# A change to a kernel

A Trainium2 kernel in raw Bass. Each change is traced through the code before it is run; then its result is given, and at the end why.

## The inputs

From the reference program:

~~~python
kernel_name = 'mk_recurrent_d2_jaxref_r8_80c78b'
~~~

The reference program's inputs, by name, type and shape:

~~~text
L0_attn_x: float32 [1, 1024, 256]
L0_attn_Wq: float32 [256, 256]
L0_attn_bq: float32 [256]
L0_attn_Wk: float32 [256, 256]
L0_attn_bk: float32 [256]
L0_attn_Wv: float32 [256, 256]
L0_attn_bv: float32 [256]
L0_attn_Wo: float32 [256, 256]
L0_attn_bo: float32 [256]
L0_ffn_wq_gate: int32 [704, 256]
L0_ffn_s_gate: float32 [704]
L0_ffn_wq_up: int32 [704, 256]
L0_ffn_s_up: float32 [704]
L0_ffn_wq_down: int32 [256, 704]
L0_ffn_s_down: float32 [256]
L1_attn_Wq: float32 [256, 2048]
L1_attn_Wk: float32 [256, 512]
L1_attn_Wv: float32 [256, 512]
L1_attn_Wo: float32 [2048, 256]
L1_ffn_Wr: float32 [8, 256]
L1_ffn_Wg: float32 [8, 176, 256]
L1_ffn_Wu: float32 [8, 176, 256]
L1_ffn_Wd: float32 [8, 256, 176]
L1_ffn_Wsg: float32 [352, 256]
L1_ffn_Wsu: float32 [352, 256]
L1_ffn_Wsd: float32 [256, 352]
~~~

## The kernel

This version passes the check below. Parts that the changes do not touch are left out, as marked.

~~~python
from contextlib import ExitStack
import numpy as np
import concourse.bass as bass
from concourse import mybir
F32, F32R = mybir.dt.float32, mybir.dt.float32r
F16, BF16, I32 = mybir.dt.float16, mybir.dt.bfloat16, mybir.dt.int32
ALU = mybir.AluOpType
ACT = mybir.ActivationFunctionType
AX = mybir.AxisListType
P = 128
T = 1024
D = 256
NT = T // P
NK = D // P
HALF = 512
NC = T // HALF
# ... lines 17 to 24 left out
KV1, GH1, DH1 = 4, 4, 128
# ... lines 26 to 31 left out
GWCOLS1 = NK * (GH1 * P + P + P)
def chunks_of(i):
    return (i * P + P + HALF - 1) // HALF
def chunks_before(units, tile_of):
    before = [0]
    for u in range(units):
        before.append(before[-1] + chunks_of(tile_of(u)))
# ... lines 39 to 51 left out
    def sem(self, name):
        return self.stack.enter_context(self.nc.semaphore(self.tag + name))
class Count:
    def __init__(self, sem, per):
        self.sem, self.per = sem, per
    def prime(self, eng):
        eng.sem_inc(self.sem, self.per)
    def at(self, g, n):
        return g * self.per + (self.per + n)
def f32(ap):
    return ap.bitcast(F32)
# ... lines 63 to 70 left out
def layer_norm(nc, tag, x_tok, xn_hi, xn_lo, ident, loads, side_jobs=None):
    with Scope(nc, tag) as s:
# ... lines 73 to 82 left out
        sd_done, norm_done = s.sem("ln_sd_done"), s.sem("ln_norm_done")
        xT_ready, hi_done, lo_done = s.sem("ln_xT_ready"), s.sem("ln_hi_done"), s.sem("ln_lo_done")
        with nc.Block() as block:
# ... lines 86 to 95 left out
            def _(dve):
# ... lines 97 to 108 left out
                dve.tensor_tensor(y[:, 1, :], y[:, 0, :], y[:, 0, :], ALU.mult).then_inc(small_done, 1)
                dve.wait_ge(small_done, 3)
                dve.tensor_tensor(y[:, 2, :], y[:, 1, :], ve[:, :], ALU.mult).then_inc(small_done, 1)
                dve.wait_ge(small_done, 4)
                dve.tensor_scalar(y[:, 1, :], y[:, 2, :], -0.5, 1.5, ALU.mult, ALU.add)\
                   .then_inc(small_done, 1)
                dve.wait_ge(small_done, 5)
                dve.tensor_tensor(rstd[:, :], y[:, 0, :], y[:, 1, :], ALU.mult).then_inc(small_done, 1)
                dve.wait_ge(small_done, 6)
                for t in range(NT):
                    dve.tensor_scalar(xn[:, t, :], x_tok[:, t, :], mv[:, t, 0:1], rstd[:, t:t + 1],
                                      ALU.subtract, ALU.mult).then_inc(norm_done, 1)
# ... lines 121 to 129 left out
            def _(pe):
                if loads:
                    pe.wait_ge(loaded, 16 * len(loads))
                for t in range(NT):
                    pe.wait_ge(norm_done, t + 1)
# ... lines 135 to 147 left out
def project0(nc, xn_hi, xn_lo, w_hi, w_lo, bias, rope_c, rope_s, ident, qT, kT, v3):
    QK = 2 * H0 * DH0
    with Scope(nc) as s:
# ... lines 151 to 164 left out
        with nc.Block() as block:
# ... lines 166 to 190 left out
            def _(dve):
                for t in range(NT):
# ... lines 193 to 204 left out
                    def table(tab, lo):
                        v = tab[:, t, :, lo::2] if lo is not None else tab[:, t, :, :]
                        n = DH0 // 2 if lo is not None else DH0
                        return v.unsqueeze(2).broadcast_to([P, 2, H0, n])
                    dve.tensor_tensor(y1, x, table(rope_c, None), ALU.mult).then_inc(rope_step, 1)
                    dve.tensor_tensor(y2[:, :, :, 0::2], x[:, :, :, 1::2], table(rope_s, 0),
                                      ALU.mult).then_inc(rope_step, 1)
                    dve.tensor_tensor(y2[:, :, :, 1::2], x[:, :, :, 0::2], table(rope_s, 1),
                                      ALU.mult).then_inc(rope_step, 1)
                    dve.wait_ge(rope_step, 4 * t + 3)
                    dve.tensor_tensor(rot[:, t % 2, :], t1[:, :], t2[:, :], ALU.add).then_inc(rope_step, 1)
                    for a, z in enumerate((zq, zk)):
                        r = rot[:, t % 2, a * D:a * D + D].rearrange("p (h d) -> p h d", h=H0)\
                            .unsqueeze(2).broadcast_to([P, H0, 2, DH0])
# ... lines 219 to 239 left out
            def _(act):
                for t in range(NT + 1):
                    if t < NT:
# ... lines 243 to 245 left out
                        for a, z in enumerate((zq, zk)):
                            r = rot[:, t % 2, a * D:a * D + D].rearrange("p (h d) -> p h d", h=H0)\
                                .unsqueeze(2).broadcast_to([P, H0, 2, DH0])
# ... lines 249 to 257 left out
def attention0(nc, qT, kT, v3, ident, ident_bf, mask, att):
    PER = 2 * NT * GH0
    tile_of = lambda u: u // GH0 % NT
    before = chunks_before(PER, tile_of)
    CH = before[-1]
    RING = 3
    with Scope(nc) as s:
# ... lines 265 to 267 left out
        prob = s.sb("a0_prob", [P, RING, T], F32)
# ... lines 269 to 272 left out
        rinv = s.sb("a0_rinv", [P, 2, GH0], F32)
# ... lines 274 to 277 left out
        zeroed = s.sem("a0_zeroed")
        staged = [s.sem(f"a0_staged{b}") for b in range(2)]
        scores_ready, max_done, exp_done = s.sem("a0_scores_ready"), s.sem("a0_max_done"), s.sem("a0_exp_done")
        pT_ready, hi_done, lo_done = s.sem("a0_pT_ready"), s.sem("a0_hi_done"), s.sem("a0_lo_done")
        o_ready, o_taken, rinv_done, out_done = (s.sem("a0_o_ready"), s.sem("a0_o_taken"),
                                                 s.sem("a0_rinv_done"), s.sem("a0_out_done"))
        NSTAGE = 2 * (GH0 // 2) + 1 + 1
        with nc.Block() as block:
            @block.sync
            def _(sp):
                sp.wait_ge(zeroed, 4)
# ... lines 289 to 306 left out
            def _(pool):
                for b in range(2):
                    for e in range(2):
                        rows = slice(64 - 64 * e, 128 - 64 * e)
                        pool.memset(f32(qs[b][rows, e::2, :]), 0.0).then_inc(zeroed, 1)
            @block.tensor
            def _(pe):
                with pe.Fori(0, 2, 1) as g:
                    for step in range(PER + 5):
                        if step < PER:
                            u = step
                            i, h, b = tile_of(u), u % GH0, u // (PER // 2)
# ... lines 319 to 321 left out
                            if u >= 2:
                                pe.wait_ge(exp_done, g * PER + (u - 1))
# ... lines 324 to 330 left out
                        if 3 <= step < PER + 3:
                            u = step - 3
                            i = tile_of(u)
                            pe.wait_ge(exp_done, g * PER + (u + 1))
                            for c in range(chunks_of(i)):
# ... lines 336 to 339 left out
                                for j in js:
                                    last = pe.transpose(X[m % 2][:, (j % 4) * P:(j % 4) * P + P],
                                                        prob[:, u % RING, j * P:j * P + P], ident[:, :])
                                last.then_inc(pT_ready, 1)
                        if step >= 5:
                            u = step - 5
                            i, h, b = tile_of(u), u % GH0, u // (PER // 2)
# ... lines 347 to 360 left out
            def _(act):
                with act.Fori(0, 2, 1) as g:
                    for step in range(PER + 3):
                        if 1 <= step < PER + 1:
                            u = step - 1
                            i = tile_of(u)
# ... lines 367 to 370 left out
                            act.activation(prob[:, u % RING, 0:n], S[u % 2][:, 0:n], ACT.Exp,
                                           bias=neg_max[:, u % 8:u % 8 + 1],
                                           accum_out=sums[:, u // GH0 % 4, u % GH0:u % GH0 + 1])\
                               .then_inc(exp_done, 1)
                        if step >= 3:
                            u = step - 3
                            i = tile_of(u)
# ... lines 378 to 387 left out
            def _(dve):
                with dve.Fori(0, 2, 1) as g:
                    for step in range(PER + 9):
                        if step < PER:
                            u = step
                            n = (tile_of(u) + 1) * P
# ... lines 394 to 396 left out
                        if 3 <= step < PER + 3:
                            u = step - 3
                            i = tile_of(u)
# ... lines 400 to 408 left out
                        if step >= 9 and step % GH0 == 1:
# ... lines 410 to 413 left out
                            dve.reciprocal(rinv[:, r % 2, :], sums[:, r % 4, :]).then_inc(rinv_done, 1)
# ... lines 415 to 418 left out
                            dve.wait_ge(rinv_done, g * done + (r + 1))
                            dve.wait_ge(o_taken, g * done + (r + 1))
                            dve.tensor_tensor(
# ... lines 422 to 424 left out
                                rinv[:, r % 2, :].unsqueeze(2).broadcast_to([P, GH0, DH0]),
                                ALU.mult).then_inc(out_done, 1)
def project_out0(nc, att, wo_hi, wo_lo, bo, ident, sT):
    with Scope(nc) as s:
# ... lines 429 to 431 left out
        acc = [s.ps(f"o0_acc{c}", [P, 2 * HALF]) for c in range(NC)]
        aT_ready, hi_done, lo_done, y_ready, y_done = (
            s.sem("o0_aT_ready"), s.sem("o0_hi_done"), s.sem("o0_lo_done"), s.sem("o0_y_ready"), s.sem("o0_y_done"))
        with nc.Block() as block:
            @block.tensor
            def _(pe):
# ... lines 438 to 443 left out
                for c in range(NC):
                    pe.wait_ge(lo_done, NK * (c + 1))
                    sl = slice(c * HALF, c * HALF + HALF)
                    for m in range(NK):
                        three_pass(pe, acc[c][:, m * HALF:m * HALF + HALF],
                                   [(wo_hi[:, k, m * P:m * P + P], wo_lo[:, k, m * P:m * P + P],
# ... lines 450 to 461 left out
            def _(dve):
# ... lines 463 to 471 left out
                for c in range(NC):
                    for m in range(NK):
                        n += 1
                        dve.wait_ge(y_ready, n)
                        dve.tensor_scalar(sT[:, m, c * HALF:c * HALF + HALF],
                                          acc[c][:, m * HALF:m * HALF + HALF],
                                          bo[:, m:m + 1], None, ALU.add).then_inc(y_done, 1)
def gated_ffn(nc, tag, tiles, weights, cols, offset, scales, down_scale, xn_hi, xn_lo, gate_hi, gT,
              side_loads=None, side_jobs=None):
    routed = gate_hi is not None
    with Scope(nc) as s:
# ... lines 483 to 495 left out
        acc = [s.ps(f"{tag}_acc{c}", [P, HALF]) for c in range(NK * NC)]
# ... lines 497 to 504 left out
        zeroed, opened, all_down, g_done = (s.sem(f"{tag}_zeroed"), s.sem(f"{tag}_opened"),
                                            s.sem(f"{tag}_all_down"), s.sem(f"{tag}_g_done"))
        NL = 2 if scales is not None else 1
        passes = tiles // 2
        half = lambda c: slice(c * HALF, c * HALF + HALF)
        def w(t, part, k):
            at = (part * NK + k) * P
            return t[:, at:at + P]
        def down(pe, b, stop):
            for c in range(NC):
                for m in range(NK):
                    cut = slice(m * P, m * P + P)
                    last = three_pass(pe, acc[m * NC + c][:, :],
# ... lines 518 to 520 left out
        with nc.Block() as block:
            @block.sync
            def _(sp):
                sp.dma_start(raw[0][:, :], weights[0, :, :]).then_inc(loaded[0], 16)
                if scales is not None:
# ... lines 526 to 528 left out
                with sp.Fori(0, passes, 1) as g:
                    for b in range(2):
                        n = 1 - b
                        sp.wait_ge(wd_lo_done[n].sem, wd_lo_done[n].at(g, b))
                        sp.dma_start(raw[n][:, :], weights[g * 2 + (b + 1), :, :]).then_inc(loaded[n], 16)
                        if scales is not None:
                            sp.wait_ge(h_done[n].sem, h_done[n].at(g, NC * b))
                            sp.dma_start(sc[n][:, :], scales[g * 2 + (b + 1), :, :]).then_inc(loaded[n], 16)
            @block.gpsimd
            def _(pool):
                for t in (h_hi, h_lo, wd_hi, wd_lo):
                    pool.memset(f32(t[1][:, :]), 0.0).then_inc(zeroed, 1)
# ... lines 541 to 543 left out
            def _(pe):
                pe.wait_ge(zeroed, 4)
                for b in range(2):
                    down_done[b].prime(pe)
                for a in acc:
# ... lines 549 to 551 left out
                with pe.Fori(0, passes, 1) as g:
                    for b in range(2):
# ... lines 554 to 559 left out
                        for c in range(NC):
                            pe.wait_ge(h_done[1 - b].sem, h_done[1 - b].at(g, c + 1 if b else 0))
# ... lines 562 to 570 left out
                        pe.wait_ge(wd_lo_done[1 - b].sem, wd_lo_done[1 - b].at(g, b))
                        pe.wait_ge(h_lo_done[1 - b].sem, h_lo_done[1 - b].at(g, NC * b))
                        down(pe, 1 - b, False).then_inc(down_done[1 - b].sem, 1)
                pe.wait_ge(wd_lo_done[1].sem, wd_lo_done[1].at(passes - 1, 1))
                pe.wait_ge(h_lo_done[1].sem, h_lo_done[1].at(passes - 1, NC))
                down(pe, 1, True).then_inc(all_down, 1)
            @block.scalar
            def _(act):
# ... lines 579 to 583 left out
                with act.Fori(0, passes, 1) as g:
                    for b in range(2):
                        for c in range(NC):
                            act.wait_ge(gate_ready[b], g * NC + (c + 1))
                            act.wait_ge(h_done[1 - b].sem, h_done[1 - b].at(g, c + 1 if b else 0))
                            act.activation(sg[:, c, :], G[c][:, :], ACT.Silu,
                                           **({"scale": sc[b][:, 0:1]} if scales is not None else {}))\
                               .then_inc(silu_done[b], 1)
                            if c == 0:
                                act.wait_ge(down_done[b].sem, down_done[b].at(g, b))
# ... lines 594 to 598 left out
                        for c in range(NC):
                            act.wait_ge(h_done[b].sem, h_done[b].at(g, c + 1))
# ... lines 601 to 603 left out
                for m in range(NK):
                    for c in range(NC):
                        act.activation(gT[:, m, half(c)], acc[m * NC + c][:, :], ACT.Silu,
                                       **({"scale": down_scale[:, m:m + 1]} if down_scale is not None else {}))\
                           .then_inc(g_done, 1)
            @block.vector
            def _(dve):
# ... lines 611 to 618 left out
                with dve.Fori(0, passes, 1) as g:
                    for b in range(2):
                        for c in range(NC):
# ... lines 622 to 629 left out
                            dve.wait_ge(h_hi_done[1 - b].sem, h_hi_done[1 - b].at(g, c + 1 if b else 0))
                            dve.wait_ge(h_lo_done[1 - b].sem, h_lo_done[1 - b].at(g, c + 1 if b else 0))
                            if routed:
                                dve.tensor_tensor(h1[:, c, :], U[c][:, :], sg[:, c, :], ALU.mult)\
# ... lines 634 to 636 left out
                                dve.tensor_tensor(hh[:, c, :], G[c][:, :], h1[:, c, :], ALU.mult)\
                                   .then_inc(h_done[b].sem, 1)
                            else:
                                dve.scalar_tensor_tensor(hh[:, c, :], U[c][:, :], sc[b][:, 1:2], sg[:, c, :],
                                                         ALU.mult, ALU.mult).then_inc(h_done[b].sem, 1)
                        for c in range(NC):
                            dve.wait_ge(h_hi_done[b].sem, h_hi_done[b].at(g, c + 1))
                            dve.tensor_tensor(h_lo[b][:, half(c)], hh[:, c, :], f32(h_hi[b][:, half(c)]),
                                              ALU.subtract).then_inc(h_lo_done[b].sem, 1)
def combine0(nc, xT, sT, gT, ident, x_tok):
    with Scope(nc) as s:
# ... lines 648 to 651 left out
        with nc.Block() as block:
            @block.vector
            def _(dve):
                for c in range(NC):
                    sl = slice(c * HALF, c * HALF + HALF)
                    dve.tensor_tensor(prod[:, :, sl], sT[:, :, sl], gT[:, :, sl], ALU.mult)\
# ... lines 658 to 678 left out
def route1(nc, xn_hi, xn_lo, wr, earlier, ident, gate_hi):
    E = 16
    with Scope(nc) as s:
# ... lines 682 to 692 left out
        wr_hi_done, step, act_step = s.sem("r1_wr_hi_done"), s.sem("r1_step"), s.sem("r1_act_step")
        logits_ready, lt_ready, wt_ready = s.sem("r1_logits_ready"), s.sem("r1_lt_ready"), s.sem("r1_wt_ready")
        zeroed, g_hi_done = s.sem("r1_zeroed"), s.sem("r1_g_hi_done")
        with nc.Block() as block:
            @block.gpsimd
            def _(pool):
                pool.memset(f32(gate_hi[:, :]), 0.0).then_inc(zeroed, 1)
                pool.memset(wt[:, :, E1:E1 + 1], 1.0).then_inc(zeroed, 1)
                pool.memset(wt[:, :, E1 + 1:E], 0.0).then_inc(zeroed, 1)
            @block.scalar
            def _(act):
# ... lines 704 to 710 left out
                act.wait_ge(zeroed, 3)
# ... lines 712 to 716 left out
            def _(pe):
# ... lines 718 to 729 left out
                pe.wait_ge(zeroed, 3)
# ... lines 731 to 735 left out
            def _(dve):
# ... lines 737 to 743 left out
                wide = lambda v: v.unsqueeze(2).broadcast_to([P, NT, E1])
# ... lines 745 to 751 left out
                dve.reciprocal(rank[:, 0, 0:NT], sm[:, :]).then_inc(step, 1)
                done(5)
                dve.tensor_tensor(e[:, 2, :, :], e[:, 1, :, :], wide(rank[:, 0, 0:NT]), ALU.mult)\
                   .then_inc(step, 1)
                done(6)
                this = e[:, 2, :, :].unsqueeze(3).broadcast_to([P, NT, E1, E1])
                other = e[:, 2, :, :].unsqueeze(2).broadcast_to([P, NT, E1, E1])
                c4 = lambda n: cmp[:, n, :, :].rearrange("p t (a b) -> p t a b", a=E1)
                dve.tensor_tensor(c4(0), other, this, ALU.is_gt).then_inc(step, 1)
                dve.tensor_tensor(c4(1), other, this, ALU.is_equal).then_inc(step, 1)
                done(8)
                dve.tensor_tensor(cmp[:, 2, :, :], cmp[:, 1, :, :],
                                  earlier[:, :].unsqueeze(1).broadcast_to([P, NT, E1 * E1]), ALU.mult)\
                   .then_inc(step, 1)
                done(9)
                dve.tensor_tensor(cmp[:, 1, :, :], cmp[:, 0, :, :], cmp[:, 2, :, :], ALU.add)\
                   .then_inc(step, 1)
                done(10)
                dve.tensor_reduce(rank[:, 0, :].rearrange("p (t e) -> p t e", t=NT), c4(1), AX.X, ALU.add)\
                   .then_inc(step, 1)
                done(11)
                dve.tensor_scalar(rank[:, 1, :], rank[:, 0, :], float(TOPK) - 0.5, None, ALU.is_lt)\
                   .then_inc(step, 1)
                done(12)
                dve.tensor_tensor(wt[:, :, 0:E1], e[:, 2, :, :],
                                  rank[:, 1, :].rearrange("p (t e) -> p t e", t=NT), ALU.mult)\
                   .then_inc(step, 1)
                for c in range(NC):
                    sl = slice(c * HALF, c * HALF + HALF)
                    dve.wait_ge(g_hi_done, c + 1)
                    dve.tensor_tensor(gate_hi[32:32 + E, sl], WT[c][0:E, :], f32(gate_hi[0:E, sl]),
                                      ALU.subtract).then_inc(step, 1)
def attention1(nc, xn_hi, xn_lo, raw, w_hi, w_lo, w_qkv, w_out, rope_c, rope_s, ident, ident_bf, mask, acc):
    PER = NT * GH1
    PAIRS = PER // 2
    tile_of = lambda u: u // GH1
    FIRST = NT // NC * GH1
    NH = GH1 + 2
    NP = NH * NC
    RH = GH1 + 1
    QC = RH * NC
    head_of = lambda n: (GH1, *range(GH1), GH1 + 1)[n % NH]
    bank_of = lambda n: n % 4 if n < NH else 3 - 2 * (n % 2)
    chunk_at = lambda u: chunks_before(PER, tile_of)[u] + (1 if u < FIRST else NC)
    CH = chunk_at(PER)
    V_CHUNK = (0, chunk_at(FIRST) - 1)
    chunk_in_step = lambda step: NH + step // 2 if step % 2 == 0 and 0 <= step < 2 * NH else None
    RP, RX = 3, 2
    with Scope(nc) as s:
        zero = s.sb("a1_zero", [P, 1], F32)
        wo_hi = s.sb("a1_wo_hi", [P, GH1, D], F32R)
        wo_lo = s.sb("a1_wo_lo", [P, GH1, D], F32R)
        q_hi = s.sb("a1_q_hi", [P, GH1 + 1, T], F32R)
        q_lo = s.sb("a1_q_lo", [P, GH1 + 1, T], F32R)
        vT = s.sb("a1_vT", [P, T], F32)
        v_hi = s.sb("a1_v_hi", [P, T], F32R)
        v_lo = s.sb("a1_v_lo", [P, T], F32R)
        swapped = s.sb("a1_swapped", [P, 2, HALF], F32)
        t1 = s.sb("a1_t1", [P, 2, HALF], F32)
        t2 = s.sb("a1_t2", [P, 2, HALF], F32)
        rot = s.sb("a1_rot", [P, 2, HALF], F32)
        prob = s.sb("a1_prob", [P, RP, T], F32)
        p_hi = s.sb("a1_p_hi", [P, RX, NT, 2, P], F32R)
        p_lo = s.sb("a1_p_lo", [P, RX, NT, 2, P], F32R)
        o_hi = s.sb("a1_o_hi", [P, GH1, HALF], F32R)
        o_lo = s.sb("a1_o_lo", [P, GH1, HALF], F32R)
        neg_max = s.sb("a1_neg_max", [P, 8], F32)
        sums = s.sb("a1_sums", [P, 8], F32)
        rinv = s.sb("a1_rinv", [P, 8], F32)
        S = [s.ps(f"a1_S{b}", [P, 2 * HALF]) for b in range(2)]
        X = [s.ps(f"a1_X{b}", [P, HALF]) for b in range(2)]
        O = [s.ps(f"a1_O{b}", [P, HALF]) for b in range(2)]
        proj = [S[n // 2][:, (n % 2) * HALF:(n % 2) * HALF + HALF] for n in range(4)]
        loaded, w_step = s.sem("a1_loaded"), Count(s.sem("a1_w_step"), 4)
        proj_ready, swap_done, terms_done, rot_done = (Count(s.sem("a1_proj_ready"), NP), s.sem("a1_swap_done"),
                                                       s.sem("a1_terms_done"), s.sem("a1_rot_done"))
        q_hi_done, q_lo_done = s.sem("a1_q_hi_done"), s.sem("a1_q_lo_done")
        vT_done = s.sem("a1_vT_done")
        scores_ready, max_done, exp_done = s.sem("a1_scores_ready"), s.sem("a1_max_done"), s.sem("a1_exp_done")
        rinv_done, norm_done = s.sem("a1_rinv_done"), s.sem("a1_norm_done")
# ... lines 832 to 838 stand in the diff
                with sp.Fori(0, KV1, 1) as g:
                    sp.wait_ge(w_step.sem, w_step.at(g, 0))
                    sp.dma_start(raw[:, 0:GH1 * D], w_out[g, :, :]).then_inc(loaded, 16)
                    sp.wait_ge(w_step.sem, w_step.at(g, 2))
# ... lines 843 to 853 stand in the diff
                    pool.tensor_tensor(hi, raw[:, 0:n], zero[:, :].broadcast_to([P, n]), ALU.add)\
                        .then_inc(w_step.sem, 1)
# ... lines 856 to 867 stand in the diff
                    pool.wait_ge(loaded, g * 32 + 32)
                    pool.wait_ge(proj_ready.sem, proj_ready.at(g, NP))
                    split(flat(w_hi[:, :, :]), flat(w_lo[:, :, :]), GWCOLS1, 2)
            @block.tensor
            def _(pe):
                proj_ready.prime(pe)
                y_ready.prime(pe)
                def project(n):
                    m, sl = head_of(n), slice(n // NH * HALF, n // NH * HALF + HALF)
                    three_pass(pe, proj[bank_of(n)],
                               [(w_hi[:, k, m * P:m * P + P], w_lo[:, k, m * P:m * P + P],
                                 xn_hi[:, k, sl], xn_lo[:, k, sl]) for k in range(NK)])\
                        .then_inc(proj_ready.sem, 1)
                def transpose_v(c):
                    pe.wait_ge(vT_done, g * NC + (c + 1))
                    if c:
                        pe.wait_ge(lo_done, g * CH + (V_CHUNK[c] - 1))
                    for j in range(4):
                        t = 4 * c + j
                        last = pe.transpose(X[V_CHUNK[c] % 2][:, j * P:j * P + P], vT[:, t * P:t * P + P],
                                            ident[:, :])
                    last.then_inc(x_ready, 1)
                def project_out(m):
                    three_pass(pe, O[m][:, :],
# ... lines 892 to 906 stand in the diff
                    for step in range(PER + 6):
                        if step < PER:
                            u = step
                            i, h = tile_of(u), u % GH1
                            n, rows = (i + 1) * P, slice(i * P, i * P + P)
                            if u >= 2:
                                pe.wait_ge(exp_done, g * PER + (u - 1))
                            if u == FIRST:
                                pe.wait_ge(q_lo_done, g * QC + QC)
                                pe.wait_ge(vT_done, g * NC + NC)
                            for a in range(0, n, HALF):
                                e = min(a + HALF, n)
                                three_pass(pe, S[u % 2][:, a:e],
                                           [(q_hi[:, h, rows], q_lo[:, h, rows],
                                             q_hi[:, GH1, a:e], q_lo[:, GH1, a:e])], stop=e != n)
                            pe.matmul(S[u % 2][:, n - P:n], ident_bf[:, :], mask[:, :], start=False,
                                      stop=True).then_inc(scores_ready, 1)
                        if step == 0:
# ... lines 925 to 930 stand in the diff
                            pe.wait_ge(norm_done, g * PER + (u + 1))
                            for c in range(chunks_of(i)):
                                m = chunk_at(u) + c
                                if m >= 2:
                                    pe.wait_ge(lo_done, g * CH + (m - 1))
                                for j in range(4 * c, min(4 * c + 4, i + 1)):
                                    last = pe.transpose(X[m % 2][:, (j % 4) * P:(j % 4) * P + P],
                                                        prob[:, u % RP, j * P:j * P + P], ident[:, :])
                                last.then_inc(x_ready, 1)
                        if step == FIRST + 5:
                            pe.wait_ge(o_lo_done.sem, o_lo_done.at(g, PAIRS // 2))
                            pe.wait_ge(w_step.sem, w_step.at(g, 2))
                            for m in range(NK):
                                project_out(m)
                        if 5 <= step < PER + 5 and step % 2 == 1:
                            p = (step - 5) // 2
                            i = tile_of(2 * p)
                            pe.wait_ge(lo_done, g * CH + chunk_at(2 * p + 1) + chunks_of(i))
                            if p % 8 >= 2:
                                pe.wait_ge(o_lo_done.sem, o_lo_done.at(g, p - 1))
                            else:
                                pe.wait_ge(y_done.sem, y_done.at(g, p % 8 + 1 + (NK if p >= 8 else 0)))
                            three_pass(pe, O[p % 2][:, 0:2 * P],
                                       [(v_hi[:, j * P:j * P + P], v_lo[:, j * P:j * P + P],
                                         p_hi[:, p % RX, j].rearrange("p h c -> p (h c)"),
                                         p_lo[:, p % RX, j].rearrange("p h c -> p (h c)"))
                                        for j in range(i + 1)]).then_inc(o_ready, 1)
                        n = chunk_in_step(step)
                        if n is not None:
                            if n == NH + 1:
                                pe.wait_ge(vT_done, g * NC + 1)
                            if n >= NH + 2:
# ... lines 963 to 968 stand in the diff
            @block.scalar
            def _(act):
                def exchange(n):
                    act.wait_ge(proj_ready.sem, proj_ready.at(g, n + 1))
                    c, r = n // NH, n - n // NH
                    if head_of(n) > GH1:
                        act.activation(vT[:, c * HALF:c * HALF + HALF], proj[bank_of(n)], ACT.Copy)\
                           .then_inc(vT_done, 1)
                        return
                    if r >= 2:
                        act.wait_ge(terms_done, g * 2 * QC + 2 * (r - 2) + 2)
                    for e in range(2):
                        act.activation(swapped[64 * e:64 * e + 64, r % 2, :],
                                       proj[bank_of(n)][64 - 64 * e:128 - 64 * e, :], ACT.Copy)\
                           .then_inc(swap_done, 1)
                def q_high(n):
                    m, c, r = head_of(n), n // NH, n - n // NH
                    if m > GH1:
                        return
                    act.wait_ge(rot_done, g * QC + (r + 1))
                    act.activation(q_hi[:, m, c * HALF:c * HALF + HALF], rot[:, r % 2, :],
                                   ACT.Copy, scale=SCALE1 if m < GH1 else 1.0).then_inc(q_hi_done, 1)
                def v_high(c):
                    act.wait_ge(x_ready, g * CH + (V_CHUNK[c] + 1))
                    act.activation(v_hi[:, c * HALF:c * HALF + HALF], X[V_CHUNK[c] % 2][:, :], ACT.Copy)\
                       .then_inc(hi_done, 1)
                with act.Fori(0, KV1, 1) as g:
                    for n in range(NH + 1):
                        if n < NH:
                            exchange(n)
                        if n >= 1:
                            q_high(n - 1)
                    for step in range(PER + 5):
                        if step == 1:
                            v_high(0)
                        if step == FIRST + 3:
                            v_high(1)
                        if 1 <= step < PER + 1:
                            u = step - 1
                            n = (tile_of(u) + 1) * P
                            act.wait_ge(max_done, g * PER + (u + 1))
                            if u >= RP:
                                act.wait_ge(x_ready, g * CH + chunk_at(u - RP) + chunks_of(tile_of(u - RP)))
                            act.activation(prob[:, u % RP, 0:n], S[u % 2][:, 0:n], ACT.Exp,
                                           bias=neg_max[:, u % 8:u % 8 + 1],
                                           accum_out=sums[:, u % 8:u % 8 + 1]).then_inc(exp_done, 1)
                        if 3 <= step < PER + 3:
                            u = step - 3
                            i, p = tile_of(u), u // 2
                            if p >= RX:
                                act.wait_ge(o_ready, g * PAIRS + (p - RX + 1))
                            for c in range(chunks_of(i)):
                                m = chunk_at(u) + c
                                js = slice(4 * c, min(4 * c + 4, i + 1))
                                act.wait_ge(x_ready, g * CH + (m + 1))
                                act.activation(p_hi[:, p % RX, js, u % 2, :],
# ... lines 1025 to 1031 stand in the diff
                            act.activation(prob[:, u % RP, 0:n], prob[:, u % RP, 0:n], ACT.Copy,
                                           scale=rinv[:, u % 8:u % 8 + 1]).then_inc(norm_done, 1)
                        if step >= 6 and step % 2 == 0:
                            p = (step - 6) // 2
                            i, h = tile_of(2 * p), 2 * p % GH1
                            act.wait_ge(o_ready, g * PAIRS + (p + 1))
                            if p % 8 == 0:
                                act.wait_ge(y_ready.sem, y_ready.at(g, NC * NK if p else NK))
                            act.activation(o_hi[:, h:h + 2, (i % 4) * P:(i % 4) * P + P],
                                           O[p % 2][:, 0:2 * P].rearrange("p (h c) -> p h c", h=2),
                                           ACT.Copy).then_inc(o_hi_done, 1)
                        if chunk_in_step(step - 1) is not None:
                            exchange(chunk_in_step(step - 1))
                        if chunk_in_step(step - 3) is not None:
# ... lines 1046 to 1052 stand in the diff
                    m, c, r = head_of(n), n // NH, n - n // NH
                    if m > GH1:
                        return
                    sl, b = slice(c * HALF, c * HALF + HALF), r % 2
                    dve.wait_ge(swap_done, g * 2 * QC + 2 * r + 2)
                    if r >= 2:
                        dve.wait_ge(rot_done, g * QC + (r - 1))
                    dve.tensor_tensor(t1[:, b, :], proj[bank_of(n)], rope_c[:, sl], ALU.mult)\
                       .then_inc(terms_done, 1)
                    dve.tensor_tensor(t2[:, b, :], swapped[:, b, :], rope_s[:, sl], ALU.mult)\
                       .then_inc(terms_done, 1)
                def add_y(g, c, m):
                    n = (NK if c == 0 else 0) + m
                    at = acc[:, m, c * HALF:c * HALF + HALF]
                    dve.wait_ge(y_ready.sem, y_ready.at(g, n + 1))
                    dve.wait_ge(y_done.sem, y_done.at(g, n))
                    dve.tensor_tensor(at, O[m][:, :], at, ALU.add).then_inc(y_done.sem, 1)
                def q_low(n):
                    m, c, r = head_of(n), n // NH, n - n // NH
                    if m > GH1:
                        return
                    sl = slice(c * HALF, c * HALF + HALF)
                    dve.wait_ge(q_hi_done, g * QC + (r + 1))
                    dve.scalar_tensor_tensor(q_lo[:, m, sl], rot[:, r % 2, :],
                                             SCALE1 if m < GH1 else 1.0, f32(q_hi[:, m, sl]),
                                             ALU.mult, ALU.subtract).then_inc(q_lo_done, 1)
                def v_low(c):
                    sl = slice(c * HALF, c * HALF + HALF)
                    dve.wait_ge(hi_done, g * CH + (V_CHUNK[c] + 1))
                    dve.tensor_tensor(v_lo[:, sl], X[V_CHUNK[c] % 2][:, :], f32(v_hi[:, sl]), ALU.subtract)\
                       .then_inc(lo_done, 1)
                with dve.Fori(0, KV1, 1) as g:
                    for n in range(NH + 1):
                        if n < NH:
                            rope_terms(n)
                        if n >= 1:
                            q_low(n - 1)
                    for m in range(NK):
                        add_y(g, 1, m)
                    for step in range(PER + 6):
                        if 2 <= step < PER + 2:
                            u = step - 2
                            dve.wait_ge(exp_done, g * PER + (u + 1))
                            dve.reciprocal(rinv[:, u % 8:u % 8 + 1], sums[:, u % 8:u % 8 + 1])\
                               .then_inc(rinv_done, 1)
                        if step < PER:
                            u = step
                            n = (tile_of(u) + 1) * P
                            dve.wait_ge(scores_ready, g * PER + (u + 1))
                            dve.tensor_reduce(neg_max[:, u % 8:u % 8 + 1], S[u % 2][:, 0:n], AX.X,
                                              ALU.max, negate=True).then_inc(max_done, 1)
                        if step == 1:
                            v_low(0)
                        if step == FIRST + 3:
                            v_low(1)
                        if 3 <= step < PER + 3:
                            u = step - 3
                            i, p = tile_of(u), u // 2
                            for c in range(chunks_of(i)):
                                m = chunk_at(u) + c
                                js = slice(4 * c, min(4 * c + 4, i + 1))
                                dve.wait_ge(hi_done, g * CH + (m + 1))
                                dve.tensor_tensor(p_lo[:, p % RX, js, u % 2, :],
                                                  X[m % 2][:, 0:(js.stop - js.start) * P]
                                                  .rearrange("p (a c) -> p a c", c=P),
                                                  f32(p_hi[:, p % RX, js, u % 2, :]),
                                                  ALU.subtract).then_inc(lo_done, 1)
                        if 6 <= step < PER + 5 and step % 2 == 0:
                            p = (step - 6) // 2
                            i, h = tile_of(2 * p), 2 * p % GH1
                            sl = slice((i % 4) * P, (i % 4) * P + P)
                            dve.wait_ge(o_hi_done, g * PAIRS + (p + 1))
                            dve.tensor_tensor(o_lo[:, h:h + 2, sl],
                                              O[p % 2][:, 0:2 * P].rearrange("p (h c) -> p h c", h=2),
                                              f32(o_hi[:, h:h + 2, sl]), ALU.subtract)\
                               .then_inc(o_lo_done.sem, 1)
                        if chunk_in_step(step - 1) is not None:
                            rope_terms(chunk_in_step(step - 1))
                        if chunk_in_step(step - 3) is not None:
                            q_low(chunk_in_step(step - 3))
                        if step == FIRST + 5:
# ... lines 1134 to 1137 left out
def combine1(nc, xT, sT, gT, out):
    with Scope(nc) as s:
# ... lines 1140 to 1142 left out
        with nc.Block() as block:
            @block.vector
            def _(dve):
                for k in range(NK):
                    dve.tensor_tensor(prod[:, k, :], sT[:, k, :], gT[:, k, :], ALU.mult)\
# ... lines 1148 to 1157 left out
def build(nc, a):
    with Scope(nc) as s:
# ... lines 1160 to 1170 left out
        wo_hi = s.sb("wo_hi", [P, NK, D], F32R)
        wo_lo = s.sb("wo_lo", [P, NK, D], F32R)
        split = s.sem("w0_split")
        with Scope(nc) as s0:
# ... lines 1175 to 1177 left out
            with Scope(nc) as s1:
# ... lines 1179 to 1194 left out
                def split_weights(pool, loaded):
# ... lines 1196 to 1199 left out
                    for src, hi, lo in ((w0, w0_hi, w0_lo), (wo, wo_hi, wo_lo)):
# ... lines 1201 to 1210 left out
            project_out0(nc, att, wo_hi, wo_lo, bo, ident, sT)
# ... lines 1212 to 1217 left out
        with Scope(nc) as s1:
            raw = s1.sb("wqkv_raw", [P, GWCOLS1], F32)
            w_hi = s1.sb("wqkv_hi", [P, NK, (GH1 + 2) * P], F32R)
            w_lo = s1.sb("wqkv_lo", [P, NK, (GH1 + 2) * P], F32R)
# ... lines 1222 to 1243 left out
def _constants():
# ... lines 1245 to 1261 left out
    c["earlier"] = np.broadcast_to((b < e).astype(f).reshape(1, -1), (P, E1 * E1)).copy()
# ... lines 1263 to 1279 left out
def kernel(**inputs):
# ... lines 1281 to 1301 left out
    q = x["L1_attn_Wq"].reshape(NK, P, KV1, GH1 * DH1)
# ... lines 1303 to 1306 left out
    arrays["wo1"] = np.ascontiguousarray(
        x["L1_attn_Wo"].reshape(KV1, GH1, P, D).transpose(0, 2, 1, 3).reshape(KV1, P, GH1 * D))
# ... lines 1309 to 1316 left out
~~~

## The check

Each version is built for the chip and then run in the instruction-level simulator with its race detector on. The run must end, and the outputs must be finite and agree with the reference within bounds. A version can fail by a data race, a semaphore race, a deadlock, NaN or inf, wrong values, a read of memory that it has not written, or a refusal by the build. The simulator fills memory that was never written with NaN and refuses most reads of bytes that still belong to an earlier tile. The race detector takes semaphore waits and drains, with what follows from them, as order. Queue order serves between TensorE's matmuls and transposes, except in the row-tile case below; on another engine it does not order a compute instruction's write after an earlier compute instruction's read, whatever the distance. It also counts as data races, when nothing orders them, two engines on one PSUM bank and 32-partition quadrant, reads included; two matmuls from different row tiles of one tiling mode into one bank and quadrant; and two Pool instructions in which different Q7 cores both read or both write the same 16 partitions, the cores being counted from each operand's start partition. A wait on an engine's compute instruction covers its earlier compute instructions. Most reads of SBUF or PSUM bytes last written under another tensor's name are refused, padding included.

## Change 1, to the kernel above

~~~diff
--- before.py
+++ after.py
@@ -832,7 +832,7 @@
         x_ready, hi_done, lo_done = s.sem("a1_x_ready"), s.sem("a1_hi_done"), s.sem("a1_lo_done")
         o_ready, o_hi_done, o_lo_done = s.sem("a1_o_ready"), s.sem("a1_o_hi_done"), Count(s.sem("a1_o_lo_done"), PAIRS)
         y_ready, y_done = Count(s.sem("a1_y_ready"), NC * NK), Count(s.sem("a1_y_done"), NC * NK)
-        zeroed = s.sem("a1_zeroed")
+        zeroed, zero_done = s.sem("a1_zeroed"), s.sem("a1_zero_done")
         with nc.Block() as block:
             @block.sync
             def _(sp):
@@ -843,11 +843,8 @@
                     sp.dma_start(raw[:, :], w_qkv[g + 1, :, :]).then_inc(loaded, 16)
             @block.gpsimd
             def _(pool):
-                pool.memset(acc[:, :, :], 0.0).then_inc(zeroed, 1)
-                pool.memset(zero[:, :], 0.0).then_inc(zeroed, 1)
-                for t in (o_hi, o_lo, wo_hi, wo_lo):
-                    pool.memset(f32(t[:, :, :]), 0.0).then_inc(zeroed, 1)
-                pool.wait_ge(zeroed, 6)
+                pool.memset(zero[:, :], 0.0).then_inc(zero_done, 1)
+                pool.wait_ge(zero_done, 1)
                 w_step.prime(pool)
                 flat = lambda v: v.rearrange("p a b -> p (a b)")
                 def split(hi, lo, n, done):
@@ -856,12 +853,26 @@
                     pool.wait_ge(w_step.sem, w_step.at(g, done + 1))
                     pool.tensor_tensor(lo, raw[:, 0:n], f32(hi), ALU.subtract).then_inc(w_step.sem, 1)
                 with pool.Fori(0, KV1, 1) as g:
-                    for r in range(QC):
+                    def rope_sum(r):
                         pool.wait_ge(terms_done, g * 2 * QC + 2 * r + 2)
                         if r >= 2:
                             pool.wait_ge(q_lo_done, g * QC + (r - 1))
                         pool.tensor_tensor(rot[:, r % 2, :], t1[:, r % 2, :], t2[:, r % 2, :], ALU.add)\
                             .then_inc(rot_done, 1)
+                    def divide(u):
+                        n = (tile_of(u) + 1) * P
+                        pool.wait_ge(rinv_done, g * PER + (u + 1))
+                        pool.tensor_tensor(prob[:, u % RP, 0:n], prob[:, u % RP, 0:n],
+                                           rinv[:, u % 8:u % 8 + 1].broadcast_to([P, n]), ALU.mult)\
+                            .then_inc(norm_done, 1)
+                    for r in range(RH):
+                        rope_sum(r)
+                    for step in range(1, FIRST + 2):
+                        if step >= 2:
+                            divide(step - 2)
+                        n = chunk_in_step(step - 1)
+                        if n is not None and head_of(n) <= GH1:
+                            rope_sum(n - n // NH)
                     pool.wait_ge(loaded, g * 32 + 16)
                     pool.wait_ge(y_ready.sem, y_ready.at(g, NK))
                     split(flat(wo_hi[:, :, :]), flat(wo_lo[:, :, :]), GH1 * D, 0)
@@ -892,15 +903,14 @@
                                [(wo_hi[:, h, m * P:m * P + P], wo_lo[:, h, m * P:m * P + P],
                                  o_hi[:, h, :], o_lo[:, h, :]) for h in range(GH1)])\
                         .then_inc(y_ready.sem, 1)
-                pe.wait_ge(zeroed, 6)
+                for n in range(4):
+                    project(n)
+                pe.wait_ge(zeroed, 5)
                 with pe.Fori(0, KV1, 1) as g:
-                    pe.wait_ge(w_step.sem, w_step.at(g, 0))
-                    for n in range(NH):
-                        if n >= 4:
-                            pe.wait_ge(terms_done, g * 2 * QC + 2 * (n - 4) + 1)
-                        if n == 4:
-                            pe.wait_ge(o_lo_done.sem, o_lo_done.at(g, 0))
-                            project_out(0)
+                    pe.wait_ge(o_lo_done.sem, o_lo_done.at(g, 0))
+                    project_out(0)
+                    for n in range(4, NH):
+                        pe.wait_ge(terms_done, g * 2 * QC + 2 * (n - 4) + 1)
                         project(n)
                     project_out(1)
                     pe.wait_ge(q_lo_done, g * QC + RH)
@@ -925,6 +935,11 @@
                             transpose_v(0)
                         if step == FIRST + 3:
                             transpose_v(1)
+                        if step == PER + 2:
+                            pe.wait_ge(w_step.sem, w_step.at(g, 4))
+                            pe.wait_ge(exp_done, g * PER + PER)
+                            project(0)
+                            project(1)
                         if 3 <= step < PER + 3:
                             u = step - 3
                             i = tile_of(u)
@@ -963,6 +978,8 @@
                                 r = n - 2 - n // NH
                                 pe.wait_ge(terms_done, g * 2 * QC + 2 * r + 1)
                             project(n)
+                    for n in (2, 3):
+                        project(n)
                 pe.wait_ge(o_lo_done.sem, o_lo_done.at(KV1, 0))
                 for m in range(NK):
                     project_out(m)
@@ -1025,7 +1042,7 @@
                                                X[m % 2][:, 0:(js.stop - js.start) * P]
                                                .rearrange("p (a c) -> p a c", c=P),
                                                ACT.Copy).then_inc(hi_done, 1)
-                        if 2 <= step < PER + 2:
+                        if FIRST + 2 <= step < PER + 2:
                             u = step - 2
                             n = (tile_of(u) + 1) * P
                             act.wait_ge(rinv_done, g * PER + (u + 1))
@@ -1046,7 +1063,9 @@
                             q_high(chunk_in_step(step - 3))
             @block.vector
             def _(dve):
-                dve.wait_ge(zeroed, 6)
+                for t in (acc, o_hi, o_lo, wo_hi, wo_lo):
+                    dve.memset(t[:, :, :] if t is acc else f32(t[:, :, :]), 0.0).then_inc(zeroed, 1)
+                dve.wait_ge(zeroed, 5)
                 y_done.prime(dve)
                 o_lo_done.prime(dve)
                 def rope_terms(n):
~~~

### Trace

1. Hunks in order.
- Semaphores: `zero_done` is added.
- Pool head: one memset of `zero`, a wait on `zero_done`, then `w_step.prime`.
- Pool loop: `rope_sum` is split into 5 calls plus interleaved ones. `divide(u)` writes `prob[u % 3]`, reads `rinv`, increments `norm_done`.
- PE head: `project(0..3)` moves ahead of the loop, `zeroed` becomes 5, the wait `w_step.at(g, 0)` is removed, `project_out(0)` comes first.
- PE step 34: waits, then `project(0)`, `project(1)` into the banks of `S[0]`.
- PE loop end: `project(2)`, `project(3)` into `S[1]`.
- ACT: division only from `FIRST + 2`.
- DVE head: five memsets incrementing `zeroed`.

2. Constants: PER=32, FIRST=16, NH=6, NP=12, RH=5, QC=10, PAIRS=16. `head_of(0..5)` is 4,0,1,2,3,5. `bank_of(0..5)` is 0,1,2,3,0,1; later even n use bank 3, odd n bank 1. `chunk_in_step` gives n=6..11 at steps 0,2,..,10.

3. Do the Pool sums still number ten? `range(RH)` gives r=0..4. Steps 1,3,5,7,9 see n=6,7,8,9,10, so r=5,6,7,8,9. Step 11 sees n=11 with head 5 and is skipped. Total is 10 = QC. `divide(step - 2)` for steps 2..17 covers u=0..15, and ACT from step 18 starts at u=16. Each u is divided once.

4. Can the interleaving deadlock?
- Pool step 1 waits `terms_done` 12, from DVE step 1. That needs `exchange(6)` at ACT step 1, from `project(6)` at PE step 0. `v_low(0)` before it needs only `transpose_v(0)`.
- Pool step 2 divides u=0 after the reciprocal of DVE step 2; PE step 3 waits for it.
- Pool step 3 divides u=1, then `rope_sum(6)` waits `terms_done` 14, at the tail of DVE step 3. DVE step 3 needs `hi_done` for u=0, hence `norm_done` 1, already given. Its `rope_terms(7)` needs `exchange(7)`, from PE step 2.
- PE step 5 needs `norm_done` 3, from Pool step 4, which follows `rope_sum(6)`, hence DVE step 3, and the reciprocal of DVE step 4.
- At Pool step 5, r=7 needs `q_lo_done` 6, given by `q_low(6)` in DVE step 3, whose `q_high(6)` needs `rot_done` 6 from Pool step 1.
- Pool step 9, r=9, waits `q_lo_done` 8 from DVE step 7. PE step 11 needs u=8, which Pool divides at step 10.

Every edge goes to an equal or earlier step without returning, so no cycle forms.

5. `norm_done` now has two incrementing engines. Could ACT's increment for u=16 satisfy the wait for u=15? ACT step 18 first copies u=15 after `act.wait_ge(x_ready, g * CH + (m + 1))` with m=16. PE raises that after `pe.wait_ge(norm_done, g * PER + (u + 1))` with value 32g+16. ACT's 17th increment therefore follows Pool's 16th and PE's wait. Across trips, Pool's `divide(0)` waits `rinv_done` 32(g+1)+1, which follows `exp_done` of the new u=0, which ACT issues after its u=31 division; a wait on that exp covers the earlier division. PE has also passed its u=31 wait before producing the new scores. No wait has two possible satisfiers.

6. `prob` and `rinv` under `divide`. The exponential precedes: `rinv_done` follows DVE's `exp_done` wait. PE reads after `norm_done`. The exp of u+3 overwrites only after `x_ready` of u, hence after the divide. ACT lost its `rinv_done` waits for u<16; do they protect `sums[u % 8]`? The exp of u=8 waits `x_ready` of u=5, which implies `norm_done` 6 and so `rinv_done` 6, beyond the reciprocal of u=0. On trip entry u=0..2 reuse `sums` slots whose readers ACT itself awaited in u=16..31. `rinv[u % 8]` is rewritten at u+8 after exp u+8, which follows the division of u+5. Both close.

7. Is the Pool operation legal? Output and both inputs are SBUF F32, start partition 0, [128,n]; the broadcast is along the free axis. The Trainium skill's GPSIMD page says consecutive Pool instructions are not a barrier between Q7 cores. Here every core touches only its own partitions, and the one read of a fresh Pool write (`zero`, then `hi`) has waits (`zero_done`, `done + 1`).

8. Who orders the DVE memsets? PE waits `zeroed` 5 before `project_out(0)`. Pool's first write of `wo_hi` waits `y_ready.at(0, 2)`, raised by PE after that wait. ACT's first `o_hi` write waits `y_ready` too. DVE waits 5 before touching `acc`. The four early projections read none of these five. `zero` is read by Pool alone.

9. `proj_ready` counts: the prime gives 12, early projects 16, n=4..11 bring 24 = `at(0, NP)`. Pool overwrites `w_hi` only at 24. Then the next four raise it to 28, and `exchange(0)` of g=1 waits `at(1, 1)` = 25. In general the eighth in-loop project reaches 12(g+2), so new weights never overtake old reads. The removed `w_step.at(g, 0)` equals 4g+4 = `at(g - 1, 4)`, the value PE now awaits at step 34. For g=0 it was met by the prime alone, which no split in this function precedes, so the first weights come from before the block. The call lines in `build` are left out; `xn_hi` is read on the same footing.

10. Does `project(0)` at step 34 hit `S[0]` in use? `pe.wait_ge(exp_done, g * PER + PER)` covers exps of u=30 and u=31, and each exp waited the DVE maximum through `max_done`. All readers of `S[0]` and `S[1]` are finished, so banks 0 to 3 are free. `project(2)`, `project(3)` take banks 2 and 3; meanwhile ACT's `exchange(0)` reads bank 0, a different bank. `project(4)` reuses bank 0 after `terms_done` 20g+1, the DVE read that itself follows the swaps; n=5 waits 20g+3 for bank 1.

11. Does step 34 wait in a circle? `w_step.at(g, 4)` needs `loaded` 32g+32, which SP starts after `w_step.at(g, 2)`. That needs Pool past u=15 and `y_ready.at(g, 2)`, both early; PE step 21 also needs `w_step.at(g, 2)`, which needs Pool past step 17. `proj_ready.at(g, 12)` comes at PE step 10. Nothing in it needs PE's u=31 transpose. This closes.

12. `project_out(0)` at the trip head waits `o_lo_done.at(g, 0)` = 16g+16, all pairs of the previous trip. Pair 15 is issued at PE step 35, taken by ACT and DVE at step 36, before either begins the next trip. Thus `O[0]`, `O[1]` are free and `wo` is still old, since Pool waits `y_ready.at(g, NK)`.

13. ACT now may begin `exchange(0)` while PE finishes the trip. Its `swapped[.., 0]` was last read for r=8, before r=9's `rot_done`, which ACT awaited. `q_high(0)` rewrites `q_hi` after ACT's last exp, hence after the last scores. In the last trip the extra projections use slice 4, already loaded and split by the unchanged code; its contents are in left-out lines, and no one reads the products.

14. No fault remains. The riskiest new access is `divide` writing `prob` from Pool with `norm_done` shared with ACT; it is closed by ACT's `x_ready` wait for u=15 ahead of its u=16 division. The early write of `S[0]` is closed by the full `exp_done` wait. The forecast is a pass.

Verdict before the run: it passes the check (chance of passing: 88 in 100).

### Result

The version passed the check.

## Why change 1 passed

A near version failed with a semaphore race:

~~~text
SemaphoreRace: Pool (I-5201) waits for semaphore $243 a1_zeroed >= 1, which can be met by Pool (I-5199) (incremented it to 1) and also by DVE (I-7114) (incremented it to 2), DVE (I-7115) (incremented it to 3): on hardware the wait may pass after either.
~~~

From that version to this one:

~~~diff
--- before.py
+++ after.py
@@ -833,5 +833,5 @@
         o_ready, o_hi_done, o_lo_done = s.sem("a1_o_ready"), s.sem("a1_o_hi_done"), Count(s.sem("a1_o_lo_done"), PAIRS)
         y_ready, y_done = Count(s.sem("a1_y_ready"), NC * NK), Count(s.sem("a1_y_done"), NC * NK)
-        zeroed = s.sem("a1_zeroed")
+        zeroed, zero_done = s.sem("a1_zeroed"), s.sem("a1_zero_done")
         with nc.Block() as block:
             @block.sync
@@ -844,6 +844,6 @@
             @block.gpsimd
             def _(pool):
-                pool.memset(zero[:, :], 0.0).then_inc(zeroed, 1)
-                pool.wait_ge(zeroed, 1)
+                pool.memset(zero[:, :], 0.0).then_inc(zero_done, 1)
+                pool.wait_ge(zero_done, 1)
                 w_step.prime(pool)
                 flat = lambda v: v.rearrange("p a b -> p (a b)")
@@ -868,9 +868,10 @@
                     for r in range(RH):
                         rope_sum(r)
-                    for step in range(2, FIRST + 2):
+                    for step in range(1, FIRST + 2):
+                        if step >= 2:
+                            divide(step - 2)
                         n = chunk_in_step(step - 1)
                         if n is not None and head_of(n) <= GH1:
                             rope_sum(n - n // NH)
-                        divide(step - 2)
                     pool.wait_ge(loaded, g * 32 + 16)
                     pool.wait_ge(y_ready.sem, y_ready.at(g, NK))
@@ -905,5 +906,5 @@
                 for n in range(4):
                     project(n)
-                pe.wait_ge(zeroed, 6)
+                pe.wait_ge(zeroed, 5)
                 with pe.Fori(0, KV1, 1) as g:
                     pe.wait_ge(o_lo_done.sem, o_lo_done.at(g, 0))
@@ -1065,5 +1066,5 @@
                 for t in (acc, o_hi, o_lo, wo_hi, wo_lo):
                     dve.memset(t[:, :, :] if t is acc else f32(t[:, :, :]), 0.0).then_inc(zeroed, 1)
-                dve.wait_ge(zeroed, 6)
+                dve.wait_ge(zeroed, 5)
                 y_done.prime(dve)
                 o_lo_done.prime(dve)
~~~

The five large memsets moved to DVE, while Pool still clears `zero`, which the split reads as `zero[:, :].broadcast_to([P, n])`. The easiest place to break was the startup count. In the near version Pool's `pool.memset(zero[:, :], 0.0).then_inc(zeroed, 1)` shared `zeroed` with DVE's memsets, and Pool then ran `pool.wait_ge(zeroed, 1)`. The message names exactly that: the wait can be met by Pool I-5199, or by DVE I-7114 and I-7115, so reaching 1 does not show that `zero` was written.

Here Pool increments `zero_done` once and runs `pool.wait_ge(zero_done, 1)`. Only its own memset can meet that wait. `zeroed` receives five increments, all from DVE, and both `pe.wait_ge(zeroed, 5)` and `dve.wait_ge(zeroed, 5)` ask for the full five. The kernel before the change had all six memsets on Pool and waited for 6, so neither a second engine nor a partial count arose.

The deciding rule comes from the message: a wait must not be satisfiable by different, unordered increments. `norm_done` also has two incrementing engines, but ACT's division of u=16 follows its `x_ready` wait for u=15, which PE raises only after `norm_done` reached 32g+16.

On a chip. No chip run of this version is shown, and a pass in the simulator leaves that open.

The trace in hindsight. The forecast was right. Step 5 did most to decide it, ordering the two engines on `norm_done`; steps 9 and 10 closed the early projections. Recounted: ten rope sums, chunk 16 for u=15, `proj_ready` 24 then 28 against a wait for 25, and `w_step` 4g+4. Steps 7 and 8 name the `zero_done` and `zeroed` waits but do not test why one semaphore could not serve both engines while Pool waits for only 1, which is what the near run exposes. Step 9's source of the first weights and step 13's extra slice rest on left-out lines; the pass settles both for the simulator only.

To carry over. When some of a group of startup memsets move to another engine, recount every wait on their shared semaphore: a wait for less than the total must have each increment it does not count ordered after the wait or after the increments it counts, or its own semaphore.
